# A change to a kernel

A Trainium2 kernel in raw Bass for eight cores. Each change is traced through the code before it is run; then its result is given, and at the end why.

## The inputs

From the reference program:

~~~python
kernel_name = 'mk_recurrent_d1_jaxref_1024_9f5075'
def setup_inputs(seed: int = 0):
    np.random.seed(seed)
    _w = jnp.asarray
    def _L0_attn_setup():
        import jax, jax.numpy as jnp
        import numpy as np
        DECAY_MIN = 0.9
        DECAY_MAX = 0.999
        def _reference_tuple_inner(x, Wq, Wk, Wv, Wo, bo, Wg, bg, decay_param):
            B, L, D = x.shape
            M = Wq.shape[1]
            decay = DECAY_MIN + jax.nn.sigmoid(decay_param) * (DECAY_MAX - DECAY_MIN)
            q = x @ Wq
            k = x @ Wk
            v = x @ Wv
            gates = jax.nn.sigmoid(x @ Wg + bg)[..., 0]
            S0 = jnp.zeros((B, M, M), x.dtype)
            def scan_fn(S, inp):
                q_t, k_t, v_t, g_t = inp
                gk = k_t * g_t[:, None]
                gv = v_t * g_t[:, None]
                S = decay * S + gk[:, :, None] * gv[:, None, :]
                out_t = jnp.einsum('bd,bde->be', q_t, S)
                return (S, out_t)
            S_final, outs = jax.lax.scan(scan_fn, S0, (q.transpose(1, 0, 2), k.transpose(1, 0, 2), v.transpose(1, 0, 2), gates.T))
            outs = outs.transpose(1, 0, 2)
            y = outs @ Wo + bo
            return (y, S_final)
        key = jax.random.key(seed)
        ks = jax.random.split(key, 6)
        B, L, D, M = (8, 4096, 1024, 64)
        s = 0.02
        return {'x': jax.random.normal(ks[0], (B, L, D), jnp.float32), 'Wq': jax.random.normal(ks[1], (D, M), jnp.float32) * s, 'Wk': jax.random.normal(ks[2], (D, M), jnp.float32) * s, 'Wv': jax.random.normal(ks[3], (D, M), jnp.float32) * s, 'Wo': jax.random.normal(ks[4], (M, D), jnp.float32) * s, 'bo': jnp.zeros((D,), jnp.float32), 'Wg': jax.random.normal(ks[5], (D, 1), jnp.float32) * s, 'bg': jnp.zeros((1,), jnp.float32), 'decay_param': jnp.full((1,), 0.5, jnp.float32)}
    _L0_attn_in = _L0_attn_setup()
    def _L0_ffn_setup():
        import jax, jax.numpy as jnp
        import numpy as np
        DIM = 1024
        HIDDEN = 3072
        SCALE = 1.0 / 127.0
        def _dequant(w_int, dtype):
            return w_int.astype(dtype) * jnp.asarray(SCALE, dtype)
        key = jax.random.key(seed)
        k_x, k_g, k_u, k_d = jax.random.split(key, 4)
        x = jax.random.normal(k_x, (4, 2048, DIM), dtype=jnp.float32)
        w_gate = jax.random.randint(k_g, (HIDDEN, DIM), -127, 128, dtype=jnp.int32)
        w_up = jax.random.randint(k_u, (HIDDEN, DIM), -127, 128, dtype=jnp.int32)
        w_down = jax.random.randint(k_d, (DIM, HIDDEN), -127, 128, dtype=jnp.int32)
        return {'x': x, 'w_gate': w_gate, 'w_up': w_up, 'w_down': w_down}
    _L0_ffn_in = _L0_ffn_setup()
    _d = {
        "L0_attn_x": _L0_attn_in["x"],
        "L0_attn_Wq": _L0_attn_in["Wq"],
        "L0_attn_Wk": _L0_attn_in["Wk"],
        "L0_attn_Wv": _L0_attn_in["Wv"],
        "L0_attn_Wo": _L0_attn_in["Wo"],
        "L0_attn_bo": _L0_attn_in["bo"],
        "L0_attn_Wg": _L0_attn_in["Wg"],
        "L0_attn_bg": _L0_attn_in["bg"],
        "L0_attn_decay_param": _L0_attn_in["decay_param"],
        "L0_ffn_w_gate": _L0_ffn_in["w_gate"],
        "L0_ffn_w_up": _L0_ffn_in["w_up"],
        "L0_ffn_w_down": _L0_ffn_in["w_down"],
    }
    _x0 = _d["L0_attn_x"]
    _d["L0_attn_x"] = jax.random.normal(jax.random.fold_in(jax.random.key(seed), 1), (4, 4096, 1024), dtype=_x0.dtype)
    del _x0
    return _d
~~~

## The kernel

This version passes the check below. Parts that the changes do not touch are left out, as marked.

~~~python
import numpy as np
import ml_dtypes
from contextlib import ExitStack
import concourse.bass as bass
import concourse.mybir as mybir
from concourse.bass_utils import run_bass_kernel_spmd
F32 = mybir.dt.float32
F16 = mybir.dt.float16
BF16 = mybir.dt.bfloat16
I32 = mybir.dt.int32
AF = mybir.ActivationFunctionType
OP = mybir.AluOpType
D = 1024
M = 64
H = 3072
N = 2048
NH = N // 2
NCH = N // 128
HCH = NCH // 2
NDC = D // 128
# ... lines 21 to 36 stand in the diff
              ("stats", 2), ("norm", 1), ("tr", 0), ("wa_load", 0),
# ... lines 38 to 109 stand in the diff
            order.append(("final_1", 7 + i))
        order += [("down_1", 8 + i), ("final_0", 8 + i)]
    order.append(("final_1", 15))
    return order
def build_nc():
    nc = bass.Bass("TRN2", target_bir_lowering=False)
    xpfm = nc.dram_tensor("xpfm", [8, 128, NDC * 256], F32, kind="ExternalInput").ap()
    xtm = nc.dram_tensor("xtm", [N, D], F32, kind="ExternalInput").ap()
# ... lines 118 to 122 left out
    out = nc.dram_tensor("out", [N, D], F32, kind="ExternalOutput").ap()
    order = stage_order()
    with ExitStack() as stack:
        E_ = stack.enter_context
        sb = lambda name, shape, dt: E_(nc.sbuf_tensor(name, shape, dt))
        xnT = sb("xnT", [128, NDC * NH], F16)
        wd = sb("wd", [128, NHC * 1024], BF16)
        hT = sb("hT", [128, NHC * NH], BF16)
# ... lines 131 to 138 stand in the diff
        kvs = sb("kvs", [128, HCH * 128], BF16)
# ... lines 140 to 150 stand in the diff
        cwn = sb("cwn", [128, 129], F32)
        bst = [sb(f"bst{i}", [128, 12], F32) for i in range(2)]
        mv = sb("mv", [128, 2 * NCH], F32)
        ve = sb("ve", [128, NCH], F32)
        rs = sb("rs", [128, NCH], F32)
        nb = sb("nb", [128, NCH], F32)
        su = sb("su", [128, 2 * NCH], F32)
        zo = sb("zo", [128, NCH], F32)
        zp = sb("zp", [128, NCH], F32)
        t16 = [sb(f"t16_{i}", [128, NCH], F32) for i in range(6)]
        g8 = sb("g8", [128, NCH], F32)
        gw8 = sb("gw8", [128, NCH], F32)
        gd8 = sb("gd8", [128, NCH], F32)
        e8 = [sb(f"e8_{i}", [128, HCH], F32) for i in range(3)]
        econst = sb("econst", [128, 1], F32)
        mhalf = sb("mhalf", [128, 1], F32)
# ... lines 167 to 177 stand in the diff
        ld_wo = sem("ld_wo")
        ld_x = [sem(f"ld_x{i}") for i in range(NXS)]
        ld_xp = [sem(f"ld_xp{i}") for i in range(2)]
        ld_gate = [sem(f"ld_gate{i}") for i in range(NGU)]
        ld_up = [sem(f"ld_up{i}") for i in range(NGU)]
# ... lines 183 to 188 left out
        pe_qkT = sem("pe_qkT")
        pe_px = sem("pe_px")
        pe_S0 = sem("pe_S0")
        pe_score = sem("pe_score")
# ... lines 193 to 198 stand in the diff
        act_xnT = sem("act_xnT")
# ... lines 200 to 205 stand in the diff
        dve_cw = sem("dve_cw")
        dve_bst = sem("dve_bst")
        dve_mv = sem("dve_mv")
        dve_ve = sem("dve_ve")
# ... lines 210 to 217 left out
        dve_pstep = sem("dve_pstep")
        dve_pve = sem("dve_pve")
        dve_pzn = sem("dve_pzn")
        dve_kvp = sem("dve_kvp")
# ... lines 222 to 227 stand in the diff
        pool_dec = sem("pool_dec")
        pool_pw = sem("pool_pw")
        pool_rs = sem("pool_rs")
# ... lines 231 to 235 left out
        def xnT_done(i):
            if xnT_by_act(i):
                return act_xnT, sum(xnT_by_act(j) for j in range(i + 1))
            return dve_xnT, sum(not xnT_by_act(j) for j in range(i + 1))
        def read_out(stage, i):
            if stage == "tr":
                return xnT_done(i)
            sem_of = {"cw": dve_cw, "kvg": dve_kvg, "qkT": act_qkT, "px": dve_px, "S0": dve_S0,
                      "score": dve_mask, "recur": dve_state}
            return sem_of[stage], i + 1
        side_bank, side_free, at = {}, {}, [None, None]
        for n, unit in enumerate(u for u in order if u[0] in SIDE and not (u[0] == "tr" and u[1] < 4)):
# ... lines 248 to 250 left out
            at[n % 2] = unit
        for i in range(4):
            side_bank["tr", i] = bank[2 + i]
        def gu_loads(idx):
            return 16 * (idx // NGU + 1)
        def hcols(hc, n0, n):
            return slice(hc * NH + n0, hc * NH + n0 + n)
# ... lines 258 to 323 stand in the diff
            pe.wait_ge(ld_const, 16)
            for stage, i in order:
                ps = side_bank.get((stage, i))
                if (stage, i) in side_free:
                    pe.wait_ge(*side_free[stage, i])
                if stage == "tr":
                    pe.wait_ge(act_norm, i + 1)
                    for dc in range(NDC):
                        mm = pe.transpose(out=ps.bitcast(F16)[:, dc * 128:(dc + 1) * 128],
                                          in_=xnt[i % 2][:, dc * 128:(dc + 1) * 128],
                                          identity=id16)
                    mm.then_inc(pe_tr, 1)
                elif stage == "cw":
                    pe.wait_ge(ld_wa, 16)
                    for dc in range(NDC):
                        mm = pe.matmul(out=ps[:, 0:129], lhsT=mean_w,
                                       rhs=wa[:, dc * WC:dc * WC + 129],
                                       start=(dc == 0), stop=(dc == NDC - 1))
                    mm.then_inc(pe_cw, 1)
                elif stage == "kvg":
                    pe.wait_ge(*xnT_done(i))
                    for dc in range(NDC):
                        c0 = dc * NH + (i % 8) * 128
                        mm = pe.matmul(out=ps[:, 0:WC], lhsT=xnT[:, c0:c0 + 128],
                                       rhs=wa[:, dc * WC:(dc + 1) * WC],
                                       start=(dc == 0), stop=(dc == NDC - 1))
                    mm.then_inc(pe_kvg, 1)
                elif stage == "qkT":
                    c = i % 8
                    pe.wait_ge(dve_kvg, i + 1)
                    pe.transpose(out=ps.bitcast(BF16)[0:M, 0:128], in_=qtk[:, c * 64:(c + 1) * 64],
                                 identity=idb)
                    pe.transpose(out=ps.bitcast(BF16)[0:M, 128:256],
# ... lines 357 to 375 stand in the diff
                elif stage == "S0":
                    pe.wait_ge(dve_kvp, 1)
                    for cc in range(NCH):
                        mm = pe.matmul(out=ps[0:M, 0:M], lhsT=kvp[:, cc * 128:cc * 128 + 64],
                                       rhs=kvp[:, cc * 128 + 64:(cc + 1) * 128],
                                       start=(cc == 0), stop=(cc == NCH - 1))
                    mm.then_inc(pe_S0, 1)
# ... lines 383 to 388 left out
                elif stage == "recur":
# ... lines 390 to 397 left out
                    v_c = kvs[:, c * 128 + 64:(c + 1) * 128]
                    pe.matmul(out=ps[0:M, 0:128], lhsT=v_c, rhs=pt[i % 2][:], start=True, stop=False)
                    pe.matmul(out=ps[0:M, 0:128], lhsT=S_bf[i % 2][:],
# ... lines 401 to 414 stand in the diff
            for stage, i in order:
                ps = side_bank.get((stage, i))
                if stage == "stats":
                    v.wait_ge(ld_x[i % NXS], 16 * (i // NXS + 1))
                    v.bn_stats(out=bst[i % 2][:, 0:6], in_=xs[i % NXS][:, 0:512])
                    v.bn_stats(out=bst[i % 2][:, 6:12],
                               in_=xs[i % NXS][:, 512:1024]).then_inc(dve_bst, 1)
# ... lines 422 to 424 left out
                    v.tensor_scalar(out=ve[:, i:i + 1], in0=mv[:, 2 * i + 1:2 * i + 2], scalar1=EPS,
                                    scalar2=None, op0=OP.add).then_inc(dve_ve, 1)
                elif stage == "norm":
                    v.wait_ge(pool_rs, i + 1)
                    v.scalar_tensor_tensor(out=nb[:, i:i + 1], in0=mv[:, 2 * i:2 * i + 1], scalar=-1.0,
                                           in1=rs[:, i:i + 1], op0=OP.mult,
                                           op1=OP.mult).then_inc(dve_nb, 1)
                elif stage == "tr" and not xnT_by_act(i):
                    v.wait_ge(pe_tr, i + 1)
                    v.tensor_copy(out=bass.AP(xnT, (i % 8) * 128, [[NDC * NH, 128], [NH, NDC], [1, 128]]),
                                  in_=ps.bitcast(F16)[:]).then_inc(dve_xnT, 1)
                elif stage == "decay_1":
                    v.wait_ge(pool_dec, 1)
                    v.tensor_scalar(out=dtmp[1][:], in0=dtmp[0][:], scalar1=1.0, scalar2=None,
                                    op0=OP.add).then_inc(dve_dcy, 1)
# ... lines 440 to 442 left out
                    v.tensor_scalar(out=dcy[:], in0=dtmp[2][:], scalar1=DECAY_MAX - DECAY_MIN,
                                    scalar2=DECAY_MIN, op0=OP.mult,
                                    op1=OP.add).then_inc(dve_dcy, 1)
# ... lines 446 to 509 left out
                elif stage == "px_gates_1":
                    v.wait_ge(pool_prs, 1)
                    v.tensor_tensor(out=t16[3][:], in0=zp[:], in1=t16[2][:],
                                    op=OP.mult).then_inc(dve_pstep, 1)
                    v.wait_ge(dve_pstep, 4)
                    v.tensor_scalar(out=t16[0][:], in0=t16[3][:], scalar1=bgb, scalar2=None,
                                    op0=OP.add).then_inc(dve_pzn, 1)
                elif stage == "px_gates_2":
                    v.wait_ge(pool_pe, 1)
                    v.wait_ge(pool_pw, 2)
                    v.tensor_scalar(out=t16[5][:], in0=t16[4][:], scalar1=1.0, scalar2=None,
                                    op0=OP.add).then_inc(dve_pstep, 1)
# ... lines 522 to 524 left out
                    v.tensor_tensor(out=t16[0][:], in0=t16[3][:], in1=t16[2][:],
                                    op=OP.mult).then_inc(dve_pstep, 1)
                    v.wait_ge(dve_pstep, 7)
                    v.tensor_tensor(out=t16[1][:], in0=t16[0][:], in1=t16[0][:],
                                    op=OP.mult).then_inc(dve_pstep, 1)
                    v.wait_ge(dve_pstep, 8)
                    v.tensor_tensor(out=t16[5][:], in0=t16[1][:], in1=pw[:, 4:4 + NCH],
                                    op=OP.mult).then_inc(dve_pstep, 1)
                    v.wait_ge(dve_pstep, 9)
                    v_all = bass.AP(kvp, 64, [[NCH * 128, 128], [128, NCH], [1, 64]])
                    v.tensor_tensor(out=v_all, in0=v_all,
                                    in1=bass.AP(t16[5], 0, [[NCH, 128], [1, NCH], [0, 64]]),
                                    op=OP.mult).then_inc(dve_kvp, 1)
                elif stage == "S0":
                    v.wait_ge(pe_S0, 1)
                    v.tensor_copy(out=S_bf[0][:], in_=ps[0:M, 0:M]).then_inc(dve_S0, 1)
                elif stage == "mask":
                    v.wait_ge(pe_score, i + 1)
                    v.scalar_tensor_tensor(out=pt[i % 2][:], in0=side_bank["score", i][:, 0:128],
                                           scalar=gd8[:, i:i + 1], in1=tril,
# ... lines 545 to 562 stand in the diff
                    v.wait_ge(act_final, 2 * i + dh + 1)
                    if dh == 0:
                        v.wait_ge(pe_wo, i + 1)
                        v.wait_ge(ld_res[i % 2], 16 * (i // 2 + 1))
                    v.tensor_tensor(out=gf[:, cols], in0=gf[:, cols], in1=bank[4 + dh][:],
                                    op=OP.mult).then_inc(dve_sg, 1)
                    v.wait_ge(dve_sg, 2 * i + dh + 1)
                    v.tensor_tensor(out=xr[i % 2][:, cols], in0=gf[:, cols],
                                    in1=xr[i % 2][:, cols], op=OP.add).then_inc(dve_res, 1)
        @block.scalar
        def _(s):
# ... lines 574 to 576 left out
            for stage, i in order:
                ps = side_bank.get((stage, i))
                if stage == "norm":
# ... lines 580 to 582 left out
                    s.activation(out=xnt[i % 2][:], in_=xs[i % NXS][:], func=AF.Identity,
                                 scale=rs[:, i:i + 1], bias=nb[:, i:i + 1]).then_inc(act_norm, 1)
                elif stage == "tr" and xnT_by_act(i):
                    s.wait_ge(pe_tr, i + 1)
                    s.activation(out=bass.AP(xnT, (i % 8) * 128, [[NDC * NH, 128], [NH, NDC], [1, 128]]),
                                 in_=ps.bitcast(F16)[:], func=AF.Copy).then_inc(act_xnT, 1)
                elif stage == "qkT":
                    c = i % 8
                    s.wait_ge(pe_qkT, i + 1)
# ... lines 592 to 607 stand in the diff
                    if i >= 1:
                        s.wait_ge(dve_res, 2 * i + dh - 1)
                    s.activation(out=gf[:, dh * 512:(dh + 1) * 512],
                                 in_=bank[2 * (i % 2) + dh][:], func=AF.Silu,
                                 scale=QS).then_inc(act_final, 1)
        @block.gpsimd
        def _(g):
            def load_gu(idx):
                buf, hc = gu[idx % NGU], idx % NHC
                g.dma_start(out=buf[:, 0:1024],
                            in_=wgu[hc][:, 0:1024]).then_inc(ld_gate[idx % NGU], 16)
                g.dma_start(out=buf[:, 1024:2048],
                            in_=wgu[hc][:, 1024:2048]).then_inc(ld_up[idx % NGU], 16)
            for stage, i in order:
# ... lines 622 to 625 left out
                elif stage == "decay_0":
                    g.wait_ge(ld_const, 16)
                    g.wait_ge(dve_const, 1)
                    g.tensor_tensor(out=dtmp[0][:], in0=econst[:], in1=decb,
                                    op=OP.pow).then_inc(pool_dec, 1)
                elif stage == "decay_1":
                    g.wait_ge(dve_dcy, 3)
                    g.tensor_tensor(out=pw[:, 0:4], in0=bass.AP(dcy, 0, [[1, 128], [0, 4]]),
                                    in1=pexp[:, 0:4], op=OP.pow).then_inc(pool_pw, 1)
                elif stage == "decay_2":
                    g.tensor_tensor(out=pw[:, 4:4 + NCH], in0=bass.AP(dcy, 0, [[1, 128], [0, NCH]]),
                                    in1=pexp[:, 4:4 + NCH], op=OP.pow).then_inc(pool_pw, 1)
                elif stage == "stats":
                    g.wait_ge(dve_ve, i + 1)
                    g.tensor_tensor(out=rs[:, i:i + 1], in0=ve[:, i:i + 1], in1=mhalf[:],
                                    op=OP.pow).then_inc(pool_rs, 1)
                elif stage == "gates_0":
                    g.wait_ge(dve_zn, i + 1)
                    g.tensor_tensor(out=e8[1][:], in0=bass.AP(econst, 0, [[1, 128], [0, HCH]]),
                                    in1=e8[0][:], op=OP.pow).then_inc(pool_e, 1)
                elif stage == "px_gates_0":
                    g.wait_ge(dve_pve, 1)
                    g.tensor_tensor(out=t16[2][:], in0=t16[1][:],
                                    in1=bass.AP(mhalf, 0, [[1, 128], [0, NCH]]),
                                    op=OP.pow).then_inc(pool_prs, 1)
                elif stage == "px_gates_1":
                    g.wait_ge(dve_pzn, 1)
                    g.tensor_tensor(out=t16[4][:], in0=bass.AP(econst, 0, [[1, 128], [0, NCH]]),
                                    in1=t16[0][:], op=OP.pow).then_inc(pool_pe, 1)
# ... lines 655 to 680 stand in the diff
                                in_=xtm[i * 128:(i + 1) * 128, :]).then_inc(ld_res[i % 2], 16)
                elif stage == "final_1":
                    y.wait_ge(dve_res, 2 * i + 2)
                    y.dma_start(out=out[i * 128:(i + 1) * 128, :],
                                in_=xr[i % 2][:]).then_inc(st_out[i % 2], 16)
# ... lines 686 to 695 left out
def make_in_maps(L0_attn_x, L0_attn_Wq, L0_attn_Wk, L0_attn_Wv, L0_attn_Wo,
# ... lines 697 to 734 left out
    for c in range(NCH):
        cexp[:, 4 + c] = N - 1 - 128 * c - p
    cst[:, 260 + NCH] = dp[0]
    cst[:, 261 + NCH] = bg[0]
    in_maps = []
    for core in range(8):
        b, hf = core // 2, core % 2
# ... lines 742 to 748 stand in the diff
        in_maps.append({
            "xpfm": xp, "xtm": xs, "wall": wall_t, "wob": wob_c,
            "wgu": wgu_c, "wdt": wdt_c, "cst": cst,
# ... lines 752 to 763 left out
    for core in range(8):
# ... lines 765 to 767 left out
~~~

## The check

Each version is built for the chip and then run in the instruction-level simulator with its race detector on. The run must end, and the outputs must be finite and agree with the reference within bounds. A version can fail by a data race, a semaphore race, a deadlock, NaN or inf, wrong values, a read of memory that it has not written, or a refusal by the build. The simulator fills memory that was never written with NaN and refuses most reads of bytes that still belong to an earlier tile.

## Change 1, to the kernel above

~~~diff
--- before.py
+++ after.py
@@ -21,16 +21,14 @@
 NHC = H // 128
 WC = 194
 NXS = 4
-NGU = 4
+NGU = 5
+NPAIR = NHC // 2
 NCST = 64 + 192 + 4 + NCH + 2
 QS = float(np.float32(1.0 / 127.0))
 EPS = 1e-5
 DECAY_MIN, DECAY_MAX = 0.9, 0.999
 SIDE = ("tr", "cw", "kvg", "qkT", "px", "S0", "score", "recur")
-HALF_0 = ([(0, 0), (1, 0), (0, 1), (1, 1)]
-          + [(hc, nh) for hc in range(2, NHC) for nh in range(2)])
-HALF_1 = [(hc, nh) for hc in range(NHC) for nh in range(2)]
-FFN = HALF_0 + HALF_1
+PLAIN = [(0, 0), (1, 0), (0, 1), (1, 1)]
 def stage_order():
     order = [("x_load", i) for i in range(NXS)]
     order += [("decay_0", 0), ("stats", 0), ("stats", 1), ("norm", 0), ("gu_load", 0),
@@ -38,72 +36,64 @@
               ("stats", 3), ("norm", 2), ("gu_load", 1), ("tr", 1), ("norm", 3),
               ("tr", 2), ("tr", 3), ("decay_1", 0)]
     order += [("x_load", i) for i in range(4, 8)]
-    head = {0: [("stats", 4), ("norm", 4), ("stats", 5), ("h", 0), ("norm", 5)],
-            1: [("tr", 4), ("kvg", 0), ("stats", 6), ("norm", 6), ("h", 1), ("gu_load", 2),
-                ("tr", 5), ("kvg", 1), ("stats", 7), ("norm", 7), ("tr", 6), ("kvg", 2),
-                ("tr", 7), ("kvg", 3), ("gu_load", 3)]}
-    slots = [[] for _ in range(2 * NHC)]
-    slots[2] = [("kvg", 4), ("px_load", 0)]
-    slots[3] = [("cw", 0), ("kvg", 5), ("decay_2", 0)]
-    slots[4] = [("kvg", 6), ("px_load", 1)]
+    order += [("plain", 0), ("stats", 4), ("norm", 4), ("stats", 5), ("h", 0), ("norm", 5),
+              ("stats", 6), ("gu_load", 2), ("stats", 7)]
+    order += [("plain", 1), ("tr", 4), ("kvg", 0), ("norm", 6), ("h", 1), ("gu_load", 3),
+              ("tr", 5), ("kvg", 1), ("norm", 7), ("tr", 6), ("kvg", 2),
+              ("gu_load", 4), ("tr", 7), ("kvg", 3)]
+    order += [("plain", 2), ("TS_0", 1), ("h", 2), ("kvg", 4), ("px_load", 0)]
+    order += [("plain", 3), ("TS_1", 1), ("h", 3), ("kvg", 5), ("decay_2", 0)]
+    slots = [[] for _ in range(4 * NPAIR)]
+    slots[4] = [("kvg", 6), ("px_load", 1), ("cw", 0)]
     slots[5] = [("kvg", 7)]
     slots[7] = [("gates_0", 0)]
     slots[9] = [("gates_1", 0)]
-    for t in range(8):
-        at = 6 + 4 * t
-        slots[at - 2].append(("px_sq", t))
-        slots[at].append(("px", 2 * t))
-        slots[at + 2].append(("px", 2 * t + 1))
-        if t + 2 < 8:
-            slots[at + 2].append(("px_load", t + 2))
-        slots[11 + 2 * t].append(("qkT", t))
-    for i in range(NXS):
-        slots[26 + 4 * i].append(("x_load", 8 + i))
-    slots[35] += [("stats", 8)]
-    slots[37] += [("px_gates_0", 0), ("norm", 8)]
-    slots[39] += [("px_gates_1", 0), ("stats", 9)]
-    slots[41] += [("px_gates_2", 0), ("norm", 9)]
+    for i in range(16):
+        slots[5 + 2 * i].append(("px_sq", i))
+        slots[7 + 2 * i].append(("px", i))
+        if i % 2 == 1 and i // 2 + 2 < 8:
+            slots[7 + 2 * i].append(("px_load", i // 2 + 2))
+    for c in range(HCH):
+        slots[10 + 2 * c].append(("qkT", c))
+    slots[38] += [("px_gates_0", 0)]
+    slots[40] += [("px_gates_1", 0)]
+    slots[41] += [("px_gates_2", 0)]
     slots[42] += [("S0", 0)]
-    slots[44] += [("stats", 10)]
     for k in range(5):
         slots[43 + k] += [("score", k), ("mask", k)]
         if k > 0:
             slots[43 + k].append(("recur", k - 1))
-    for pos in range(2 * NHC):
-        order.append(("gate_up", pos))
+    for pos in range(4, 4 * NPAIR):
+        order.append(("win", pos))
         order += [("wd_load", n) for n in range(NHC) if 6 + n * 3 // 2 == pos]
-        if pos in head:
-            order += head[pos]
-        else:
-            order += [("h", pos)] + slots[pos]
+        order += slots[pos]
+    order += [("x_load", 8 + i) for i in range(NXS)]
+    between = [[("recur", 4)], [("recur", 5), ("tr", 8)], [("recur", 6), ("tr", 10)],
+               [("recur", 7), ("tr", 12)], [("tr", 14), ("kvg", 9)], [("kvg", 11), ("kvg", 12), ("TS_0", 12)],
+               [("kvg", 14), ("TS_1", 12)], [("qkT", 8)]]
+    behind = [[("score", 5), ("mask", 5), ("stats", 8), ("norm", 8), ("stats", 9), ("norm", 9)],
+              [("score", 6), ("mask", 6), ("tr", 9), ("x_load", 12), ("stats", 10), ("norm", 10),
+               ("x_load", 13), ("stats", 11), ("norm", 11)],
+              [("score", 7), ("mask", 7), ("tr", 11), ("x_load", 14), ("stats", 12), ("norm", 12),
+               ("x_load", 15), ("stats", 13), ("norm", 13)],
+              [("tr", 13), ("kvg", 8), ("stats", 14), ("norm", 14), ("stats", 15), ("norm", 15)],
+              [("tr", 15), ("kvg", 10)], [("kvg", 13)], [("kvg", 15)], [("qkT", 9)]]
     for i in range(HCH):
         order += [("res_load", i), ("down_0", i)]
         if i > 0:
-            order += [("final_1", i - 1), ("kvg", 7 + i)]
-        if 4 + i < HCH:
-            order.append(("recur", 4 + i))
-        order += [("down_1", i), ("final_0", i), ("tr", 8 + i)]
-        if 5 + i < HCH:
-            order += [("score", 5 + i), ("mask", 5 + i)]
-        if i + NXS < HCH:
-            order.append(("x_load", 8 + i + NXS))
-        if i + 3 < HCH:
-            order.append(("stats", 8 + i + 3))
-        if i + 2 < HCH:
-            order.append(("norm", 8 + i + 2))
+            order.append(("final_1", i - 1))
+        order += between[i] + [("down_1", i), ("final_0", i)] + behind[i]
     order.append(("final_1", HCH - 1))
-    slots = [[] for _ in range(2 * NHC)]
-    slots[1] = [("kvg", 15)]
-    for c in range(HCH):
-        slots[3 + c].append(("qkT", 8 + c))
-    slots[3].append(("gates_0", 1))
-    slots[5].append(("gates_1", 1))
+    slots = [[] for _ in range(4 * NPAIR)]
+    for c in range(2, HCH):
+        slots[c].append(("qkT", 8 + c))
+    slots[2].append(("gates_0", 1))
+    slots[4].append(("gates_1", 1))
     for k in range(HCH):
-        slots[14 + 2 * k] += [("score", 8 + k), ("mask", 8 + k)]
-        slots[15 + 2 * k] += [("recur", 8 + k)]
-    for pos in range(2 * NHC):
-        order += [("gate_up", 2 * NHC + pos), ("h", 2 * NHC + pos)]
-        order += slots[pos]
+        slots[12 + 3 * k] += [("score", 8 + k), ("mask", 8 + k)]
+        slots[14 + 3 * k] += [("recur", 8 + k)]
+    for pos in range(4 * NPAIR):
+        order += [("win", 4 * NPAIR + pos)] + slots[pos]
     for i in range(HCH):
         order += [("res_load", 8 + i), ("down_0", 8 + i)]
         if i > 0:
@@ -131,8 +121,9 @@
         gu = [sb(f"gu{i}", [128, 2048], F16) for i in range(NGU)]
         xs = [sb(f"xs{i}", [128, D], F32) for i in range(NXS)]
         xnt = [sb(f"xnt{i}", [128, D], F16) for i in range(2)]
-        xp = [sb(f"xp{i}", [128, NDC * 256], BF16) for i in range(2)]
-        xpsq = [sb(f"xpsq{i}", [128, NDC * 256], BF16) for i in range(2)]
+        xpsq = [sb(f"xpsq{i}", [128, NDC * 128], BF16) for i in range(2)]
+        S_w = [sb(f"S_w{i}", [128, 1024], F16) for i in range(4)]
+        m5 = [sb(f"m5_{i}", [128, 512], F32) for i in range(2)]
         wa = sb("wa", [128, NDC * WC], BF16)
         wo = sb("wo", [M + 1, D], BF16)
         kv = sb("kv", [128, HCH * 128], BF16)
@@ -140,11 +131,10 @@
         kvp = sb("kvp", [128, NCH * 128], BF16)
         qtk = sb("qtk", [128, HCH * 64], BF16)
         qkT = sb("qkT", [M, HCH * 256], BF16)
-        outsa = sb("outsa", [M + 1, N], BF16)
+        outsa = sb("outsa", [M + 1, NH], BF16)
         pt = [sb(f"pt{i}", [128, 128], BF16) for i in range(2)]
         S_bf = [sb(f"S_bf{i}", [M, M], BF16) for i in range(2)]
-        sg = [sb(f"sg{i}", [128, 512], F32) for i in range(2)]
-        gf = sb("gf", [128, D], F32)
+        sg_all = sb("sg_all", [128, 3 * 512], F32)
         xr = [sb(f"xr{i}", [128, D], F32) for i in range(2)]
         con = sb("con", [128, NCST], F32)
         pw = sb("pw", [128, 4 + NCH], F32)
@@ -167,11 +157,16 @@
         dtmp = [sb(f"dtmp{i}", [128, 1], F32) for i in range(3)]
         dcy = sb("dcy", [128, 1], F32)
         tscr = sb("tscr", [128, 1], F32)
+        T_w = [t[:].bitcast(F16) for t in xs]
+        xp = [t[:].bitcast(BF16) for t in xr]
+        sg = [sg_all[:, 512 * i:512 * i + 512] for i in range(3)]
+        gf = sg_all[:, 0:1024]
         id16 = con[:, 0:64].bitcast(F16)
         idb, tril, mean_w = (con[:, 64 * i:64 * i + 64].bitcast(BF16) for i in range(1, 4))
         pexp = con[:, 256:260 + NCH]
         decb, bgb = con[:, 260 + NCH:261 + NCH], con[:, 261 + NCH:262 + NCH]
         bank = [E_(nc.psum_tensor(f"bank{i}", [128, 512], F32)) for i in range(8)]
+        W_A, W_B, W_D = bank[4:6], bank[0:2], bank[2:4]
         sem = lambda name: E_(nc.semaphore(name))
         ld_const = sem("ld_const")
         ld_wa = sem("ld_wa")
@@ -193,6 +188,13 @@
         pe_recur = sem("pe_recur")
         pe_gate = sem("pe_gate")
         pe_up = sem("pe_up")
+        pe_m1 = sem("pe_m1")
+        pe_m2 = sem("pe_m2")
+        pe_m3 = sem("pe_m3")
+        pe_m4 = sem("pe_m4")
+        pe_m5 = sem("pe_m5")
+        pe_m6 = sem("pe_m6")
+        pe_m7 = sem("pe_m7")
         pe_down = sem("pe_down")
         pe_wo = sem("pe_wo")
         act_norm = sem("act_norm")
@@ -200,6 +202,7 @@
         act_qkT = sem("act_qkT")
         act_pxsq = sem("act_pxsq")
         act_silu = sem("act_silu")
+        act_seed = sem("act_seed")
         act_final = sem("act_final")
         dve_const = sem("dve_const")
         dve_dcy = sem("dve_dcy")
@@ -222,6 +225,9 @@
         dve_S0 = sem("dve_S0")
         dve_mask = sem("dve_mask")
         dve_state = sem("dve_state")
+        dve_T = sem("dve_T")
+        dve_S = sem("dve_S")
+        dve_add = sem("dve_add")
         dve_h = sem("dve_h")
         dve_sg = sem("dve_sg")
         dve_res = sem("dve_res")
@@ -258,66 +264,111 @@
         block = stack.enter_context(nc.Block())
         @block.tensor
         def _(pe):
-            def gate_up(pos):
-                half, k = pos // (2 * NHC), pos % (2 * NHC)
-                hc, nh = FFN[pos]
-                idx = half * NHC + hc
-                buf = gu[idx % NGU]
-                gate, up = bank[2 * (pos % 3)], bank[2 * (pos % 3) + 1]
+            def plain(k):
+                hc, nh = PLAIN[k]
+                buf = gu[hc % NGU]
+                gate, up = bank[2 * (k % 3)], bank[2 * (k % 3) + 1]
                 if nh == 0:
-                    pe.wait_ge(ld_gate[idx % NGU], gu_loads(idx))
+                    pe.wait_ge(ld_gate[hc % NGU], gu_loads(hc))
                 if hc == 0:
-                    pe.wait_ge(*xnT_done(half * 8 + nh * 4))
-                    pe.wait_ge(*xnT_done(half * 8 + nh * 4 + 3))
-                if half == 1 and k < 3:
-                    pe.wait_ge(act_final, 16 if k else 14)
-                    if k == 2:
-                        pe.wait_ge(dve_sg, 16)
-                elif pos >= 3:
-                    pe.wait_ge(act_silu, pos - 2)
-                    pe.wait_ge(dve_h, pos - 2)
+                    pe.wait_ge(*xnT_done(nh * 4))
+                    pe.wait_ge(*xnT_done(nh * 4 + 3))
+                if k >= 3:
+                    pe.wait_ge(act_silu, k - 2)
+                    pe.wait_ge(dve_h, k - 2)
                 for dc in range(NDC):
                     mm = pe.matmul(out=gate[:], lhsT=buf[:, dc * 128:(dc + 1) * 128],
                                    rhs=xnT[:, dc * NH + nh * 512:dc * NH + nh * 512 + 512],
                                    start=(dc == 0), stop=(dc == NDC - 1))
                 mm.then_inc(pe_gate, 1)
                 if nh == 0:
-                    pe.wait_ge(ld_up[idx % NGU], gu_loads(idx))
+                    pe.wait_ge(ld_up[hc % NGU], gu_loads(hc))
                 for dc in range(NDC):
                     mm = pe.matmul(out=up[:], lhsT=buf[:, 1024 + dc * 128:1024 + (dc + 1) * 128],
                                    rhs=xnT[:, dc * NH + nh * 512:dc * NH + nh * 512 + 512],
                                    start=(dc == 0), stop=(dc == NDC - 1))
                 mm.then_inc(pe_up, 1)
+            def product(out, weight, moving, start):
+                for d in range(4):
+                    mm = pe.matmul(out=out[:], lhsT=weight(d), rhs=moving(d), start=(start and d == 0),
+                                   stop=(d == 3), skip_group_check=True)
+                return mm
+            def win(k):
+                g, q = k // 4, k % 4
+                w, half, first = g - 1, g // NPAIR, g in (1, NPAIR)
+                buf = [gu[(2 * g + i) % NGU] for i in range(2)]
+                A = lambda m, r, c: lambda d: buf[r - 1][:, m * 1024 + (4 * c - 4 + d) * 128:
+                                                         m * 1024 + (4 * c - 3 + d) * 128]
+                B = lambda r, c: lambda d: xnT[:, (4 * r - 4 + d) * NH + (c - 1) * 512:
+                                               (4 * r - 4 + d) * NH + c * 512]
+                S = lambda i, m: lambda d: S_w[i - 1][:, m * 512 + d * 128:m * 512 + (d + 1) * 128]
+                T = lambda i: lambda d: T_w[i - 1][:, d * 512:(d + 1) * 512]
+                if q == 0:
+                    if first:
+                        pe.wait_ge(ld_gate[2 * g % NGU], gu_loads(2 * g))
+                        pe.wait_ge(ld_up[2 * g % NGU], gu_loads(2 * g))
+                    if g == NPAIR:
+                        pe.wait_ge(dve_sg, 15)
+                    else:
+                        pe.wait_ge(act_silu, 4 * g)
+                    product(W_A[0], A(0, 1, 1), B(1, 1), True).then_inc(pe_m1, 1)
+                    if first:
+                        pe.wait_ge(dve_S, 4 * w + 1)
+                    product(W_D[0], S(1, 0), T(1), True).then_inc(pe_m5, 1)
+                    if g == NPAIR:
+                        pe.wait_ge(dve_sg, 16)
+                    else:
+                        pe.wait_ge(dve_h, 4 * g)
+                    product(W_A[1], A(1, 1, 1), B(1, 1), True).then_inc(pe_m1, 1)
+                    product(W_D[1], S(1, 1), T(1), True).then_inc(pe_m5, 1)
+                elif q == 1:
+                    if first:
+                        pe.wait_ge(dve_S, 4 * w + 2)
+                    pe.wait_ge(act_seed, 4 * w + 1)
+                    product(W_A[0], S(2, 0), T(2), False).then_inc(pe_m6, 1)
+                    product(W_B[0], A(0, 1, 2), B(2, 1), False).then_inc(pe_m2, 1)
+                    pe.wait_ge(act_seed, 4 * w + 3)
+                    product(W_A[1], S(2, 1), T(2), False).then_inc(pe_m6, 1)
+                    product(W_B[1], A(1, 1, 2), B(2, 1), False).then_inc(pe_m2, 1)
+                elif q == 2:
+                    if first:
+                        pe.wait_ge(dve_S, 4 * w + 4)
+                    pe.wait_ge(dve_add, 4 * w + 1)
+                    product(W_A[0], S(3, 0), T(3), False).then_inc(pe_m7, 1)
+                    product(W_D[0], S(4, 0), B(2, 2), False).then_inc(pe_m3, 1)
+                    pe.wait_ge(dve_add, 4 * w + 2)
+                    product(W_A[1], S(3, 1), T(3), False).then_inc(pe_m7, 1)
+                else:
+                    if first:
+                        pe.wait_ge(dve_T, 4 * half + 4)
+                    pe.wait_ge(dve_add, 4 * w + 3)
+                    product(W_A[0], A(0, 2, 2), T(4), False).then_inc(pe_m4, 1)
+                    product(W_D[1], S(4, 1), B(2, 2), False).then_inc(pe_m3, 1)
+                    pe.wait_ge(dve_add, 4 * w + 4)
+                    product(W_A[1], A(1, 2, 2), T(4), False).then_inc(pe_m4, 1)
             def down(i, dh):
                 for hc in range(NHC):
+                    if i % 8 == 0 and dh == 0 and hc == NHC - 2:
+                        pe.wait_ge(dve_h, (i // 8 + 1) * 4 * NPAIR)
                     mm = pe.matmul(out=bank[2 * (i % 2) + dh][:],
                                    lhsT=hT[:, hcols(hc, (i % 8) * 128, 128)],
                                    rhs=wd[:, hc * 1024 + dh * 512:hc * 1024 + dh * 512 + 512],
                                    start=(hc == 0), stop=(hc == NHC - 1))
                 mm.then_inc(pe_down, 1)
             def down_0(i):
-                half, c = i // 8, i % 8
-                last = half * 2 * NHC + 2 * NHC - 1
-                if c == 0:
-                    pe.wait_ge(dve_h, last)
-                    pe.wait_ge(act_silu, last)
+                if i == 0:
                     pe.wait_ge(ld_wd, 16 * NHC)
-                if c == 2:
-                    pe.wait_ge(dve_h, last + 1)
-                if c >= 2:
+                if i % 8 >= 2:
                     pe.wait_ge(act_final, 2 * (i - 2) + 2)
                 down(i, 0)
             def down_1(i):
-                half, c = i // 8, i % 8
-                if c == 0:
-                    pe.wait_ge(dve_h, (half + 1) * 2 * NHC)
                 if i == 0:
                     pe.wait_ge(ld_wo, 16)
-                if c >= 1:
+                if i % 8 >= 1:
                     pe.wait_ge(dve_sg, 2 * i)
                 pe.wait_ge(dve_state, i + 1)
                 for dh in range(2):
-                    mm = pe.matmul(out=bank[4 + dh][:], lhsT=outsa[:, i * 128:(i + 1) * 128],
+                    mm = pe.matmul(out=bank[4 + dh][:], lhsT=outsa[:, (i % 8) * 128:(i % 8 + 1) * 128],
                                    rhs=wo[:, dh * 512:(dh + 1) * 512], start=True, stop=True)
                 mm.then_inc(pe_wo, 1)
                 down(i, 1)
@@ -357,19 +408,16 @@
                                  in_=kv[:, c * 128:c * 128 + 64],
                                  identity=idb).then_inc(pe_qkT, 1)
                 elif stage == "px":
-                    t, j = i // 2, i % 2
-                    if j == 0:
+                    t, c0 = i // 2, i % 2 * 1024
+                    if i % 2 == 0:
                         pe.wait_ge(ld_xp[t % 2], 16 * (t // 2 + 1))
                     for dc in range(NDC):
-                        c0 = dc * 256 + j * 128
-                        pe.matmul(out=ps[:, 0:130], lhsT=xp[t % 2][:, c0:c0 + 128],
+                        pe.matmul(out=ps[:, 0:130], lhsT=xp[t % 2][:, c0 + dc * 128:c0 + (dc + 1) * 128],
                                   rhs=wa[:, dc * WC:dc * WC + 130],
                                   start=(dc == 0), stop=(dc == NDC - 1))
-                    if j == 0:
-                        pe.wait_ge(act_pxsq, t + 1)
+                    pe.wait_ge(act_pxsq, i + 1)
                     for dc in range(NDC):
-                        c0 = dc * 256 + j * 128
-                        mm = pe.matmul(out=ps[:, 130:131], lhsT=xpsq[t % 2][:, c0:c0 + 128],
+                        mm = pe.matmul(out=ps[:, 130:131], lhsT=xpsq[i % 2][:, dc * 128:(dc + 1) * 128],
                                        rhs=wa[:, 129:130],
                                        start=(dc == 0), stop=(dc == NDC - 1))
                     mm.then_inc(pe_px, 1)
@@ -401,14 +449,45 @@
                               rhs=qkT[:, c * 256:c * 256 + 128], start=False, stop=True)
                     pe.matmul(out=ps[0:M, 128:192], lhsT=kvs[:, c * 128:c * 128 + 64], rhs=v_c,
                               start=True, stop=True).then_inc(pe_recur, 1)
-                elif stage == "gate_up":
-                    gate_up(i)
+                elif stage == "plain":
+                    plain(i)
+                elif stage == "win":
+                    win(i)
                 elif stage == "down_0":
                     down_0(i)
                 elif stage == "down_1":
                     down_1(i)
         @block.vector
         def _(v):
+            def B_blk(r, c):
+                return bass.AP(xnT, (4 * r - 4) * NH + (c - 1) * 512, [[NDC * NH, 128], [NH, 4], [1, 512]])
+            def A_blk(g, r, c):
+                return bass.AP(gu[(2 * g + r - 1) % NGU], (4 * c - 4) * 128,
+                               [[2048, 128], [1024, 2], [1, 512]])
+            def wait_weights(g, r):
+                idx = 2 * g + r - 1
+                v.wait_ge(ld_gate[idx % NGU], gu_loads(idx))
+                v.wait_ge(ld_up[idx % NGU], gu_loads(idx))
+            def S1(g):
+                wait_weights(g, 2)
+                v.tensor_tensor(out=S_w[0][:], in0=A_blk(g, 2, 1), in1=A_blk(g, 2, 2),
+                                op=OP.add).then_inc(dve_S, 1)
+            def S2(g):
+                wait_weights(g, 1)
+                v.wait_ge(dve_S, 4 * (g - 1) + 1)
+                v.tensor_tensor(out=S_w[1][:], in0=S_w[0][:], in1=A_blk(g, 1, 1),
+                                op=OP.subtract).then_inc(dve_S, 1)
+            def S3(g):
+                v.tensor_tensor(out=S_w[2][:], in0=A_blk(g, 1, 1), in1=A_blk(g, 2, 1),
+                                op=OP.subtract).then_inc(dve_S, 1)
+            def S4(g):
+                v.wait_ge(dve_S, 4 * (g - 1) + 2)
+                v.tensor_tensor(out=S_w[3][:], in0=A_blk(g, 1, 2), in1=S_w[1][:],
+                                op=OP.subtract).then_inc(dve_S, 1)
+            def h_of(g, r, c, up, silu):
+                v.scalar_tensor_tensor(out=hT[:, hcols((2 * g + r - 1) % NHC, (c - 1) * 512, 512)],
+                                       in0=up, scalar=QS, in1=silu, op0=OP.mult,
+                                       op1=OP.mult).then_inc(dve_h, 1)
             v.memset(econst[:], float(np.exp(-1.0)))
             v.memset(outsa[M:M + 1, :], 1.0)
             v.memset(mhalf[:], -0.5).then_inc(dve_const, 1)
@@ -545,18 +624,80 @@
                                            op0=OP.mult, op1=OP.mult).then_inc(dve_mask, 1)
                 elif stage == "recur":
                     v.wait_ge(pe_recur, i + 1)
-                    v.tensor_copy(out=outsa[0:M, i * 128:(i + 1) * 128], in_=ps[0:M, 0:128])
+                    c = i % 8
+                    if i >= 8:
+                        v.wait_ge(pe_wo, i - 7)
+                    v.tensor_copy(out=outsa[0:M, c * 128:(c + 1) * 128], in_=ps[0:M, 0:128])
                     v.scalar_tensor_tensor(out=S_bf[1 - i % 2][:], in0=S_bf[i % 2][:],
                                            scalar=pw[0:M, 3:4], in1=ps[0:M, 128:192],
                                            op0=OP.mult, op1=OP.add).then_inc(dve_state, 1)
                 elif stage == "h":
-                    hc, nh = FFN[i]
+                    hc, nh = PLAIN[i]
                     v.wait_ge(act_silu, i + 1)
                     v.wait_ge(pe_up, i + 1)
                     v.scalar_tensor_tensor(out=hT[:, hcols(hc, nh * 512, 512)],
                                            in0=bank[2 * (i % 3) + 1][:], scalar=QS,
-                                           in1=sg[i % 2][:], op0=OP.mult,
+                                           in1=sg[i % 2], op0=OP.mult,
                                            op1=OP.mult).then_inc(dve_h, 1)
+                elif stage == "TS_0":
+                    w, half = i - 1, i // NPAIR
+                    if half == 1:
+                        v.wait_ge(pe_m4, 2 * w)
+                    v.wait_ge(*xnT_done(8 * half + 4))
+                    v.wait_ge(*xnT_done(8 * half + 7))
+                    v.tensor_tensor(out=T_w[0], in0=B_blk(1, 2), in1=B_blk(1, 1),
+                                    op=OP.subtract).then_inc(dve_T, 1)
+                    S1(i)
+                    v.wait_ge(dve_T, 4 * half + 1)
+                    v.tensor_tensor(out=T_w[1], in0=B_blk(2, 2), in1=T_w[0],
+                                    op=OP.subtract).then_inc(dve_T, 1)
+                    S2(i)
+                elif stage == "TS_1":
+                    half = i // NPAIR
+                    v.tensor_tensor(out=T_w[2], in0=B_blk(2, 2), in1=B_blk(1, 2),
+                                    op=OP.subtract).then_inc(dve_T, 1)
+                    S3(i)
+                    S4(i)
+                    v.wait_ge(dve_T, 4 * half + 2)
+                    v.tensor_tensor(out=T_w[3], in0=B_blk(2, 1), in1=T_w[1],
+                                    op=OP.subtract).then_inc(dve_T, 1)
+                elif stage == "win":
+                    g, q = i // 4, i % 4
+                    w = g - 1
+                    following = g % NPAIR != NPAIR - 1
+                    if q == 1:
+                        if following:
+                            v.wait_ge(pe_m5, 2 * w + 2)
+                            S1(g + 1)
+                        for m in range(2):
+                            v.wait_ge(act_seed, 4 * w + 2 * m + 2)
+                            v.wait_ge(pe_m6, 2 * w + m + 1)
+                            v.tensor_tensor(out=W_D[m][:], in0=W_A[m][:], in1=m5[m][:],
+                                            op=OP.add).then_inc(dve_add, 1)
+                        if following:
+                            S2(g + 1)
+                        v.wait_ge(act_silu, 4 * g + 1)
+                        v.wait_ge(pe_m2, 2 * w + 2)
+                        h_of(g, 1, 1, W_B[1][:], sg[0])
+                    elif q == 2:
+                        for m in range(2):
+                            v.wait_ge(pe_m7, 2 * w + m + 1)
+                            v.tensor_tensor(out=m5[m][:], in0=W_A[m][:], in1=m5[m][:],
+                                            op=OP.add).then_inc(dve_add, 1)
+                        if following:
+                            S3(g + 1)
+                    elif q == 3:
+                        v.wait_ge(act_silu, 4 * g + 2)
+                        v.wait_ge(dve_add, 4 * w + 4)
+                        h_of(g, 2, 2, m5[1][:], sg[1])
+                        v.wait_ge(act_silu, 4 * g + 3)
+                        v.wait_ge(pe_m3, 2 * w + 2)
+                        h_of(g, 1, 2, W_D[1][:], sg[2])
+                        v.wait_ge(act_silu, 4 * g + 4)
+                        v.wait_ge(pe_m4, 2 * w + 2)
+                        h_of(g, 2, 1, W_A[1][:], sg[0])
+                        if following:
+                            S4(g + 1)
                 elif stage in ("final_0", "final_1"):
                     dh = int(stage == "final_1")
                     cols = slice(dh * 512, (dh + 1) * 512)
@@ -592,16 +733,45 @@
                     s.activation(out=qkT[:, c * 256:(c + 1) * 256], in_=ps.bitcast(BF16)[0:M, 0:256],
                                  func=AF.Copy).then_inc(act_qkT, 1)
                 elif stage == "px_sq":
-                    s.wait_ge(ld_xp[i % 2], 16 * (i // 2 + 1))
+                    t = i // 2
+                    if i % 2 == 0:
+                        s.wait_ge(ld_xp[t % 2], 16 * (t // 2 + 1))
                     if i >= 2:
-                        s.wait_ge(pe_px, 2 * i - 2)
-                    s.activation(out=xpsq[i % 2][:], in_=xp[i % 2][:], func=AF.Square).then_inc(act_pxsq, 1)
-                elif stage == "gate_up":
+                        s.wait_ge(pe_px, i - 1)
+                    s.activation(out=xpsq[i % 2][:], in_=xp[t % 2][:, i % 2 * 1024:i % 2 * 1024 + 1024],
+                                 func=AF.Square).then_inc(act_pxsq, 1)
+                elif stage == "plain":
                     s.wait_ge(pe_gate, i + 1)
                     if i >= 2:
                         s.wait_ge(dve_h, i - 1)
-                    s.activation(out=sg[i % 2][:], in_=bank[2 * (i % 3)][:], func=AF.Silu,
+                    s.activation(out=sg[i % 2], in_=bank[2 * (i % 3)][:], func=AF.Silu,
                                  scale=QS).then_inc(act_silu, 1)
+                elif stage == "win":
+                    g, q = i // 4, i % 4
+                    w = g - 1
+                    if q == 0:
+                        for m in range(2):
+                            s.wait_ge(pe_m1, 2 * w + m + 1)
+                            s.activation(out=W_B[m][:], in_=W_A[m][:],
+                                         func=AF.Copy).then_inc(act_seed, 1)
+                            s.wait_ge(pe_m5, 2 * w + m + 1)
+                            s.activation(out=m5[m][:], in_=W_D[m][:],
+                                         func=AF.Copy).then_inc(act_seed, 1)
+                    elif q == 1:
+                        s.wait_ge(pe_m2, 2 * w + 1)
+                        s.activation(out=sg[0], in_=W_B[0][:], func=AF.Silu,
+                                     scale=QS).then_inc(act_silu, 1)
+                    elif q == 2:
+                        s.wait_ge(dve_add, 4 * w + 3)
+                        s.activation(out=sg[1], in_=m5[0][:], func=AF.Silu,
+                                     scale=QS).then_inc(act_silu, 1)
+                        s.wait_ge(pe_m3, 2 * w + 1)
+                        s.activation(out=sg[2], in_=W_D[0][:], func=AF.Silu,
+                                     scale=QS).then_inc(act_silu, 1)
+                    else:
+                        s.wait_ge(pe_m4, 2 * w + 1)
+                        s.activation(out=sg[0], in_=W_A[0][:], func=AF.Silu,
+                                     scale=QS).then_inc(act_silu, 1)
                 elif stage in ("final_0", "final_1"):
                     dh = int(stage == "final_1")
                     s.wait_ge(pe_down, 2 * i + dh + 1)
@@ -655,26 +825,37 @@
                 elif stage == "px_load":
                     if i >= 2:
                         g.wait_ge(pe_px, 2 * (i - 2) + 2)
-                        g.wait_ge(act_pxsq, i - 1)
-                    g.dma_start(out=xp[i % 2][:], in_=xpfm[i]).then_inc(ld_xp[i % 2], 16)
+                        g.wait_ge(act_pxsq, 2 * (i - 2) + 2)
+                    g.dma_start(out=xp[i % 2], in_=xpfm[i]).then_inc(ld_xp[i % 2], 16)
                 elif stage == "wd_load":
                     if i == 0:
                         g.dma_start(out=wo[:], in_=wob).then_inc(ld_wo, 16)
                     g.dma_start(out=wd[:, i * 1024:(i + 1) * 1024], in_=wdt[i]).then_inc(ld_wd, 16)
-                elif stage == "gate_up" and FFN[i][1] == 1:
-                    idx = i // (2 * NHC) * NHC + FFN[i][0]
-                    if idx + NGU < 2 * NHC:
-                        g.wait_ge(pe_up, i + 1)
-                        load_gu(idx + NGU)
+                elif stage == "plain" and i >= 2:
+                    g.wait_ge(pe_up, i + 1)
+                    load_gu(i + 3)
+                elif stage == "win":
+                    pair, w = i // 4, i // 4 - 1
+                    if i % 4 == 1 and 2 * pair + 5 < 2 * NHC:
+                        g.wait_ge(pe_m2, 2 * w + 2)
+                        load_gu(2 * pair + 5)
+                    elif i % 4 == 3 and 2 * pair + 6 < 2 * NHC:
+                        g.wait_ge(pe_m4, 2 * w + 2)
+                        load_gu(2 * pair + 6)
         @block.sync
         def _(y):
             for stage, i in order:
                 if stage == "x_load":
-                    if i >= NXS:
+                    if 8 <= i < 12:
+                        y.wait_ge((pe_m5, pe_m6, pe_m7, pe_m4)[i - 8], 2 * (NPAIR - 1))
+                    elif i >= NXS:
                         y.wait_ge(act_norm, min(i - NXS + 2, 4) if i < 8 else i - NXS + 1)
                     y.dma_start(out=xs[i % NXS][:],
                                 in_=xtm[i * 128:(i + 1) * 128, :]).then_inc(ld_x[i % NXS], 16)
                 elif stage == "res_load":
+                    if i == 0:
+                        y.wait_ge(pe_px, NCH)
+                        y.wait_ge(act_pxsq, NCH)
                     if i >= 2:
                         y.wait_ge(st_out[i % 2], 16 * (i // 2))
                     y.dma_start(out=xr[i % 2][:],
@@ -742,7 +923,7 @@
         xs = np.ascontiguousarray(x[b, hf * N:(hf + 1) * N, :])
         if hf == 1:
             xp = np.ascontiguousarray(
-                x[b, 0:N, :].T.reshape(NDC, 128, 8, 256).transpose(2, 1, 0, 3)
+                x[b, 0:N, :].T.reshape(NDC, 128, 8, 2, 128).transpose(2, 1, 3, 0, 4)
                 .reshape(8, 128, NDC * 256))
         else:
             xp = np.zeros((8, 128, NDC * 256), f32)
~~~

### Trace

1. Hunks in order.
 - Constants: `NGU` 4 to 5, `NPAIR` = 12, `PLAIN` for four chunk/half units.
 - `stage_order`: `plain` 0..3, `win` 4..95, `TS_0`/`TS_1` for pairs 1 and 12, new `between`/`behind` lists, moved x loads.
 - SBUF: smaller `xpsq`, new `S_w`, `m5`, `sg_all`, halved `outsa`; aliases `T_w` on `xs`, `xp` on `xr`, `gf` on `sg`.
 - PSUM: `W_A` = banks 4,5; `W_B` = 0,1; `W_D` = 2,3. New semaphores `pe_m1`..`pe_m7`, `act_seed`, `dve_T`, `dve_S`, `dve_add`.
 - PE: `win`, new `down` waits, px per 128 tokens. DVE: S and T sums, adds, h. ACT: seeds, silus. Pool: `load_gu` after `pe_m2`/`pe_m4`. Sync: x and residual waits. Host: `xp` layout.

2. Space, in bytes per partition. `xnT` 16384, `wd` 49152, `hT` 49152, `gu` 20480, `xs` 16384: 151552. `xnt` 4096, `xpsq` 4096, `S_w` 8192, `m5` 4096: 172032. `wa` 3104, `wo` 2048, `kv` and `kvs` 4096, `kvp` 4096, `qtk` 1024, `qkT` 4096, `outsa` 2048, `pt` and `S_bf` 768: 193312. `sg_all` 6144, `xr` 8192, `con` 1112, `pw` 80, `cwn` 516: 209356. The small tensors add 1372: 210728. The usable space is about 208 KiB, so it fits with about 2,100 to spare for padding.

3. Algebra. S1=A21+A22, S2=S1-A11, S3=A11-A21, S4=A12-S2; T1=B12-B11, T2=B22-T1, T3=B22-B12, T4=B21-T2. `W_B` = M1+M2 = C11. `W_A` = M1+M6, then `W_D` = that + M5, + M3 = C12. `W_A` + M7, plus `m5` = C22; `W_A` + M4 = C21. With T4's sign this is right. S stays an integer within 508, exact in F16.

4. Do the `start=False` products add onto ACT and DVE data? The Trainium skill's PSUM page says those engines leave the written bits alone and that an unflagged matmul adds where the bit is set. Bank 0 and 1 were last written over all 512 columns by plain 3 (or by `down` before pair 12), and bank 2,3 by M5. The bits are set, so the seeds are kept.

5. Bank reuse, g=2, w=1. PE waits `act_silu` 8 before `W_A[0]` and `W_D[0]`, and `dve_h` 8 before `W_A[1]` and `W_D[1]`. Counts: four plain, then four per pair, so 8 is the end of pair 1. M6 waits `act_seed` 5 and 7, M7 and M3 wait `dve_add` 5 and 6, M4 waits 7 and 8; each follows the matching reader. At g=12, `dve_sg` 15 and 16 cover banks 4,5, and through `act_final` 15,16 banks 2,3. Closed.

6. `sg`, `gf`, `m5`. `sg[0]` is rewritten in q=3 after `pe_m4`, which followed `dve_add` 4w+3, issued on DVE behind the h that read it. `gf` at i=0 follows `pe_down`, whose `down` waited `dve_h` 48. At g=12, `dve_sg` 16 lies behind the add that read `gf[:,0:512]`, and `dve_add` 4w+3 lies behind the other half's. Closed.

7. `T_w` over `xs`. TS_0 waits for xnT tiles 4 and 7, reached only after the norms read `xs`. x loads 8..11 wait `pe_m5`, `pe_m6`, `pe_m7`, `pe_m4` at 22 = 2*11, the last reads of pair 11. TS_0 12 waits `pe_m4` 22, also freeing `S_w`. `xr` as `xp`: `res_load` 0 waits `pe_px` 16 and `act_pxsq` 16. The rule inside `xnT_by_act` is left out.

8. `S_w` reuse: S1(g+1) waits `pe_m5` 2w+2; S2 follows a wait on `pe_m6` 2w+2, S3 on `pe_m7`, S4 on `pe_m3`. Readiness for PE in a later pair: S1, S2 precede the adds already awaited; S3 precedes `dve_h` 4g; S4 precedes `dve_add` 4w+1 of the new window. All closed for PE's reads of `S_w`.

9. Weight slots. Pair p holds idx 2p and 2p+1. `load_gu(2 * pair + 5)` writes slot (2p+5)%5 = (2p)%5, chunk 2p's own buffer, behind only `g.wait_ge(pe_m2, 2 * w + 2)`. PE's last read of it is M2, so PE is covered. Is DVE? Chunk 2p is read by S2(p), S3(p) and S4(p): `S4` has `in0=A_blk(g, 1, 2)`, columns 512..1023 and 1536..2047 of that buffer.

10. Where S4(p) stands: in window p-1, q=3, the lines are `h_of(g, 2, 1, ...)` and then `S4(g + 1)`. The h increments `dve_h` to 4p; S4 comes behind it. Take p=14, w=13. PE in q=0 waits `act_silu` 56 and `dve_h` 56, both reached before S4(14) ends. In q=1 it waits `act_seed` 53 and 55; ACT's seeds wait only `pe_m1` and `pe_m5`. M2 then brings `pe_m2` to 28. Nothing in this chain waits for `dve_S` 56 or a later DVE increment. The first such PE wait is `dve_add` 53 in q=2, behind M2.

11. Can side work close it? Pair 14 is second-half positions 8..11. `slots[8]` and `slots[9]` are empty; `slots[7]` holds only qkT 15, whose `dve_kvg` 16 came long before. Pool's own waits there are only the load waits. So `load_gu(33)` into gu[3] has no happens-before edge from S4(14)'s read of gu[28%5=3]. In the first half, p=3 looks alike: position 12 holds qkT 1, and the px load waits concern PE and ACT.

12. Do the firsts differ? p=1: S4 runs in TS_1 before h 3, so `dve_h` 4 covers it. p=12: TS_1 12 precedes final 7's `dve_sg`. Those close; the interior pairs do not. The odd slot, `load_gu(2 * pair + 6)` after `pe_m4`, is covered since PE had waited on `dve_add` 4w+4.

13. Remaining: `outsa` reuse waits `pe_wo` i-7; px host layout [half, dc, 128] agrees with `c0 + dc * 128`. The operands mix [128, 2, 512] with [128, 1024], equal in element count; the printed lines show no refusal.

14. Weighing: every count and bank closes except one. In time, S4 would probably finish before M2, so values would likely be right, but the order rests on timing alone. A detector that wants an ordering edge should report the DMA write of `gu` against DVE's S4 read. Forecast: a data race.

Verdict before the run: it fails with a data race (chance of passing: 25 in 100).

### Result

The version failed with a data race.

~~~text
RaceCondition: Single-core race (core 0)
WRITE(gu1) without proper synchronization with prior op READ(gu1) which is DVE instruction #126, but this WRITE is only synchronized with DVE instructions through #125. The current op is SDMA packets on SWDGE queue 0 (qPoolDynamic) engines 0,1,2,3,4,5,6,7,8,9,10,11,12,13,14,15 (#32 on engine 0).
Prior Instruction I-3548 : DVE TensorTensor out=[dt.float16@S_w3_set:[[1024, 128], [1, 1024]]] in=[dt.float16@gu1_set+512:[[2048, 128], [1024, 2], [1, 512]], dt.float16@S_w1_set:[[1024, 128], [1, 1024]]] op=AluOpType.subtract  update:S[dve_S]++1
Current Instruction I-5381 :  PL DMACopy out=[dt.float16@gu1_set:[[2048, 128], [1, 1024]]] in=[dt.int32@wgu_set+2883584:[[2048, 128], [1, 1024]]] queue=qPoolDynamic mode=Copy oob_is_err=True cce_op=AluOpType.bypass single_packet=False ant_dge_precooked=False  update:S[ld_gate1]+=16
~~~

## Trying a fix

Steps 9 to 11 found it. `S[dve_S]++1` with `gu1_set+512` is S4(3) reading chunk 6; `wgu_set+2883584` = 11 * 262144, so the write is `load_gu(11)` at pair 3. Pool must wait for S4(pair), count `4 * pair` of `dve_S`; `pe_m2` cannot supply it.

~~~diff
--- before.py
+++ after.py
@@ -839,4 +839,5 @@
                     if i % 4 == 1 and 2 * pair + 5 < 2 * NHC:
                         g.wait_ge(pe_m2, 2 * w + 2)
+                        g.wait_ge(dve_S, 4 * pair)
                         load_gu(2 * pair + 5)
                     elif i % 4 == 3 and 2 * pair + 6 < 2 * NHC:
~~~

S4(pair) is increment `4 * pair` of `dve_S`, also for pairs 1 and 12 through TS_1, so every early slot reload now follows the last DVE read. The count comes from the window before and needs only weights issued earlier, so no cycle arises. The odd slot is already covered by `dve_add` before M4. The remaining risk is a second fault in the aliases or left-out lines, hidden by this early stop. Chance of passing: 85 in 100.

The patched version passed the check.

The run confirms the cure: with `g.wait_ge(dve_S, 4 * pair)` behind the `pe_m2` wait, both readers of the slot are covered and no other fault shows; the patched version was not run on a chip. The change stays whole. Given up is only the freedom to issue this load before `S4(pair)` ends. A PE wait for the same count before M2 would be another place; no run tested it.

## Why change 1 failed

The deciding rule comes from code and message: a load may overwrite a buffer that other engines read only behind a wait that covers every such reader. In the earlier kernel only PE read `gu`, so the `pe_up` wait sufficed there.

On a chip nothing orders the two either. The matmuls of M1, M5, M6 and M2 in between probably let S4 finish first; whether harm occurs is not run.

The trace in hindsight. One sentence is false: step 12 says that the interior pairs do not close, but side work closes some of them. For pair 10, Pool's `px_gates_1` in `slots[40]` waits for `dve_pzn`, which DVE raises behind S4(10) and which Pool awaits before window 41's load. For pair 2, Pool's `gates_0` in `slots[7]` waits for `dve_zn`. The DVE lines that raise it are left out, but that would likely be why the report names pair 3 and not pair 2. The forecast does not change, since pairs 3 and 14 stay open. Steps 9 and 10 decided it, and they hold. The trace worked p=14; the run reported p=3, which step 11 names as alike. The message settles that the missing edge counts as a race. The patched version settles, for the simulator, the doubts about space (step 2), the seeds under `start=False` (step 4) and the mixed operand shapes (step 13). Step 7 leaned on the left-out rule in `xnT_by_act`, which did not decide the case.

To carry over. When a change gives a DMA-filled buffer a second reading engine, check that the reload's wait covers the last read of each engine, including one issued just behind the increment that the other engine's chain awaits.
